# A change to a kernel

A Trainium2 kernel in Tile. Each change is traced through the code before it is run; then its result is given, and at the end why.

## The reference

~~~python
import numpy as np
import jax
import jax.numpy as jnp
def _softmax(x, axis=-1):
    return jax.nn.softmax(x, axis=axis)
def _gelu(x):
    return jax.nn.gelu(x, approximate=True)
def _silu(x):
    return jax.nn.silu(x)
def _sigmoid(x):
    return jax.nn.sigmoid(x)
def _layernorm(x, axis=-1, eps=1e-05):
    m = jnp.mean(x, axis=axis, keepdims=True)
    v = jnp.var(x, axis=axis, keepdims=True)
    return (x - m) / jnp.sqrt(v + eps)
def _scatter_add(tgt, idx, src, axis=0):
    return tgt.at[idx].add(src)
def _segment_sum(src, seg, n):
    return jax.ops.segment_sum(src, seg, n)
kernel_name = 'mk_cond_seq_d2_seqx_r4_95e627'
def setup_inputs(seed: int=0):
    np.random.seed(seed)
    _w = jnp.asarray
    def _rec_inputs():
        import jax
        import jax.numpy as jnp
        _rk = jax.random.key(seed)
        x = 1.648e-05 + 1 * jax.random.normal(jax.random.fold_in(_rk, 1), (4, 512, 288), jnp.float32)
        _lenS = 512 - jax.random.randint(jax.random.fold_in(_rk, 7), (4,), 0, max(1, 512 // 4) + 1, jnp.int32)
        _lenS2 = 512 - jax.random.randint(jax.random.fold_in(_rk, 8), (4,), 0, max(1, 512 // 4) + 1, jnp.int32)
        cond_1152 = 0.00914911 + 1.00357 * jax.random.normal(jax.random.fold_in(_rk, 11), (4, 288), jnp.float32)
        return (x, cond_1152)
    x, cond_1152 = _rec_inputs()
    def _L0_cond_setup():
        import jax, jax.numpy as jnp
        import numpy as np
        NUM_HEADS = 16
        NUM_EXPERTS = 4
        TOP_K = 2
        LN_EPS = 1e-06
        def _ln(h):
            mu = jnp.mean(h, axis=-1, keepdims=True)
            var = jnp.var(h, axis=-1, keepdims=True)
            return (h - mu) * jax.lax.rsqrt(var + LN_EPS)
        def _modulate(h, shift, scale):
            return h * (1.0 + scale[:, None, :]) + shift[:, None, :]
        key = jax.random.key(seed)
        ks = jax.random.split(key, 12)
        B, N, C = (8, 256, 288)
        H = 4 * C
        E = NUM_EXPERTS
        s = 0.02
        return {'x': jax.random.normal(ks[0], (B, N, C), jnp.float32), 'c': jax.random.normal(ks[1], (B, C), jnp.float32), 'w_adaln': jax.random.normal(ks[2], (C, 6 * C), jnp.float32) * s, 'b_adaln': jnp.zeros((6 * C,), jnp.float32), 'w_qkv': jax.random.normal(ks[3], (C, 3 * C), jnp.float32) * s, 'b_qkv': jnp.zeros((3 * C,), jnp.float32), 'w_proj': jax.random.normal(ks[4], (C, C), jnp.float32) * s, 'b_proj': jnp.zeros((C,), jnp.float32), 'w_gate': jax.random.normal(ks[5], (C, E), jnp.float32) * s, 'w1': jax.random.normal(ks[6], (E, C, H), jnp.float32) * s, 'b1': jnp.zeros((E, H), jnp.float32), 'w2': jax.random.normal(ks[7], (E, H, C), jnp.float32) * s, 'b2': jnp.zeros((E, C), jnp.float32)}
    _L0_cond_all = _L0_cond_setup()
    _L0_cond_in = {k: v for k, v in _L0_cond_all.items() if k in ('w_adaln', 'b_adaln', 'w_qkv', 'b_qkv', 'w_proj', 'b_proj', 'w_gate', 'w1', 'b1', 'w2', 'b2')}
    del _L0_cond_all
    def _L1_cond_setup():
        import jax, jax.numpy as jnp
        import numpy as np
        from jax.scipy.linalg import expm
        N, D, COND_DIM = (288, 64, 288)
        B, T = (16, 256)
        def _rotation(cond, W, b):
            v = jax.nn.silu(cond) @ W.T + b
            iu, ju = jnp.triu_indices(D, k=1)
            A = jnp.zeros((cond.shape[0], D, D), dtype=v.dtype)
            A = A.at[:, iu, ju].set(v).at[:, ju, iu].set(-v)
            return expm(A)
        key = jax.random.key(seed)
        k1, k2, k3, k4, k5 = jax.random.split(key, 5)
        x = jax.random.normal(k1, (B, T, N), dtype=jnp.float32)
        cond = jax.random.normal(k2, (B, COND_DIM), dtype=jnp.float32)
        P = jax.random.normal(k3, (N, D), dtype=jnp.float32)
        n_skew = D * (D - 1) // 2
        bound = 1.0 / np.sqrt(COND_DIM)
        W = jax.random.uniform(k4, (n_skew, COND_DIM), minval=-bound, maxval=bound, dtype=jnp.float32)
        b = jax.random.uniform(k5, (n_skew,), minval=-bound, maxval=bound, dtype=jnp.float32)
        return {'x': x, 'cond': cond, 'P': P, 'W': W, 'b': b}
    _L1_cond_all = _L1_cond_setup()
    _L1_cond_in = {k: v for k, v in _L1_cond_all.items() if k in ('P', 'W', 'b')}
    del _L1_cond_all
    return {'x': x, 'cond_1152': cond_1152, 'L0_cond_w_adaln': _L0_cond_in['w_adaln'], 'L0_cond_b_adaln': _L0_cond_in['b_adaln'], 'L0_cond_w_qkv': _L0_cond_in['w_qkv'], 'L0_cond_b_qkv': _L0_cond_in['b_qkv'], 'L0_cond_w_proj': _L0_cond_in['w_proj'], 'L0_cond_b_proj': _L0_cond_in['b_proj'], 'L0_cond_w_gate': _L0_cond_in['w_gate'], 'L0_cond_w1': _L0_cond_in['w1'], 'L0_cond_b1': _L0_cond_in['b1'], 'L0_cond_w2': _L0_cond_in['w2'], 'L0_cond_b2': _L0_cond_in['b2'], 'L1_cond_P': _L1_cond_in['P'], 'L1_cond_W': _L1_cond_in['W'], 'L1_cond_b': _L1_cond_in['b']}
def reference(x, cond_1152, L0_cond_w_adaln, L0_cond_b_adaln, L0_cond_w_qkv, L0_cond_b_qkv, L0_cond_w_proj, L0_cond_b_proj, L0_cond_w_gate, L0_cond_w1, L0_cond_b1, L0_cond_w2, L0_cond_b2, L1_cond_P, L1_cond_W, L1_cond_b):
    import jax
    import jax.numpy as jnp
    def _L0_cond_ref(x, c, w_adaln, b_adaln, w_qkv, b_qkv, w_proj, b_proj, w_gate, w1, b1, w2, b2):
        import jax, jax.numpy as jnp
        import numpy as np
        NUM_HEADS = 16
        NUM_EXPERTS = 4
        TOP_K = 2
        LN_EPS = 1e-06
        def _ln(h):
            mu = jnp.mean(h, axis=-1, keepdims=True)
            var = jnp.var(h, axis=-1, keepdims=True)
            return (h - mu) * jax.lax.rsqrt(var + LN_EPS)
        def _modulate(h, shift, scale):
            return h * (1.0 + scale[:, None, :]) + shift[:, None, :]
        B, N, C = x.shape
        nh = NUM_HEADS
        hd = C // nh
        mod = jax.nn.silu(c) @ w_adaln + b_adaln
        sh_msa, sc_msa, g_msa, sh_mlp, sc_mlp, g_mlp = jnp.split(mod, 6, axis=-1)
        h = _modulate(_ln(x), sh_msa, sc_msa)
        qkv = (h @ w_qkv + b_qkv).reshape(B, N, 3, nh, hd).transpose(2, 0, 3, 1, 4)
        q, k, v = (qkv[0], qkv[1], qkv[2])
        attn = jax.nn.softmax(jnp.einsum('bhqd,bhkd->bhqk', q, k) * hd ** (-0.5), axis=-1)
        o = jnp.einsum('bhqk,bhkd->bhqd', attn, v).transpose(0, 2, 1, 3).reshape(B, N, C)
        o = o @ w_proj + b_proj
        x = x + g_msa[:, None, :] * o
        xn = _modulate(_ln(x), sh_mlp, sc_mlp)
        xf = xn.reshape(-1, C)
        gate_logits = xf @ w_gate
        topk_logits, topk_idx = jax.lax.top_k(gate_logits, TOP_K)
        gates = jax.nn.softmax(topk_logits, axis=-1)
        cw = jnp.sum(jax.nn.one_hot(topk_idx, NUM_EXPERTS, dtype=xf.dtype) * gates[..., None], axis=1)
        hmid = jax.nn.gelu(jnp.einsum('tc,ech->eth', xf, w1) + b1[:, None, :], approximate=True)
        eo = jnp.einsum('eth,ehc->etc', hmid, w2) + b2[:, None, :]
        moe = jnp.einsum('te,etc->tc', cw, eo).reshape(B, N, C)
        return x + g_mlp[:, None, :] * moe
    def _L1_cond_ref(x, cond, P, W, b):
        import jax, jax.numpy as jnp
        import numpy as np
        from jax.scipy.linalg import expm
        N, D, COND_DIM = (288, 64, 288)
        B, T = (16, 256)
        def _rotation(cond, W, b):
            v = jax.nn.silu(cond) @ W.T + b
            iu, ju = jnp.triu_indices(D, k=1)
            A = jnp.zeros((cond.shape[0], D, D), dtype=v.dtype)
            A = A.at[:, iu, ju].set(v).at[:, ju, iu].set(-v)
            return expm(A)
        U, _ = jnp.linalg.qr(P)
        R = _rotation(cond, W, b)
        z = jnp.einsum('btn,nd->btd', x, U)
        z_rot = jnp.einsum('btd,bde->bte', z, R)
        x_rot = x + jnp.einsum('btd,nd->btn', z_rot - z, U)
        return x_rot
    x = _L0_cond_ref(x, cond_1152, L0_cond_w_adaln, L0_cond_b_adaln, L0_cond_w_qkv, L0_cond_b_qkv, L0_cond_w_proj, L0_cond_b_proj, L0_cond_w_gate, L0_cond_w1, L0_cond_b1, L0_cond_w2, L0_cond_b2)
    x = _L1_cond_ref(x, cond_1152, L1_cond_P, L1_cond_W, L1_cond_b)
    return x
~~~

## The kernel

This version passes the check below. Parts that the changes do not touch are left out, as marked.

~~~python
import math
from contextlib import ExitStack
import concourse.bass as bass
import concourse.tile as tile
from concourse import mybir
from concourse.bass import ds, ts
from concourse.masks import make_identity
from concourse._compat import with_exitstack
F32 = mybir.dt.float32
I32 = mybir.dt.int32
AF = mybir.ActivationFunctionType
ALU = mybir.AluOpType
# ... lines 13 to 22 left out
HALVES = 2
CAPS = (640, 576, 576, 512)
FIRST = (0, 640, 1216, 1792)
SLOTS = 2304
ROW = 288 + 2 * 4
# ... lines 28 to 52 left out
):
# ... lines 54 to 57 left out
    NT = N // P
# ... lines 59 to 61 left out
    E, _, H = w1.shape
    NF = H // P
    D = pT.shape[0]
    NV = br.shape[0]
# ... lines 66 to 170 left out
    with tc.tile_pool(name="skew", bufs=1, side="right") as skew, tc.tile_pool(
        name="ps_sk", bufs=1, space=PSUM
    ) as ps_sk:
        av = skew.tile([B, NV], F32, name="av")
        brs = skew.tile([B, NV], F32, name="brs")
        nc.sync.dma_start(out=brs, in_=br.partition_broadcast(B))
        NQ = 4
        QV = NV // NQ
        for i in range(NQ):
# ... lines 180 to 188 left out
            nc.vector.tensor_add(av[:, ts(i, QV)], pa, brs[:, ts(i, QV)])
# ... lines 190 to 196 left out
        um = skew.tile([D, B, D], F32, name="um")
        for b in range(B):
            nc.sync.dma_start(out=um[:, b, :], in_=up[b : b + 1])
        pt = ps_sk.tile([D, B, D], F32, name="pt")
        for b in range(B):
            nc.tensor.transpose(pt[:, b, :], um[:, b, :], ident[:D, :D])
        nc.vector.tensor_sub(A, um, pt)
# ... lines 204 to 475 left out
    with ExitStack() as s2:
# ... lines 477 to 481 left out
        dram = s2.enter_context(tc.tile_pool(name="dram", bufs=1, space=DRAM))
# ... lines 483 to 753 left out
):
# ... lines 755 to 758 left out
    NT = N // P
# ... lines 760 to 762 left out
    E, _, H = w1.shape
    NF = H // P
    D = pT.shape[0]
    NV = br.shape[0]
# ... lines 767 to 793 left out
    dram = ctx.enter_context(tc.tile_pool(name="dram", bufs=1, space=DRAM))
    slots = [dram.tile([SLOTS, ROW], F32, name=f"slots{h}") for h in range(HALVES)]
# ... lines 796 to 837 left out
    with ExitStack() as s1:
# ... lines 839 to 1003 left out
            nc.scalar.activation(
                dst[:, k, :],
                pt[:CC, :],
                AF.Identity,
                bias=modT[:, 2 * which, k, b : b + 1],
                scale=modT[:, 2 * which + 1, k, b : b + 1],
            )
        def clear_slots():
            def clear(h, i):
                nc.gpsimd.dma_start(out=slots[h][ts(i, P), :], in_=empty)
            return [
                lambda h=h, i=i: clear(h, i)
                for h in range(HALVES)
                for i in range(SLOTS // P)
            ]
        wg = rt.tile([P, E, C], F32, name="wg")
        def gate_vectors():
            rows = ada.tile([E, C], F32, name="wgrows")
            wgd = dram.tile([E, C], F32, name="wgd")
            def turn():
                pw = ps_m.tile([P, N], F32, tag="m", name="pwg")
                for k in range(NK):
                    nc.tensor.transpose(
                        pw[:E, ts(k, CC)], wgT[:, k, :], ident[:CC, :CC]
                    )
                nc.vector.tensor_copy(rows, pw[:E, :C])
            def spread():
                nc.sync.dma_start(out=wgd, in_=rows)
                nc.sync.dma_start(
                    out=wg.rearrange("p e c -> p (e c)"),
                    in_=wgd.rearrange("e c -> (e c)").partition_broadcast(P),
                )
            return [turn, spread]
        def other_modulation():
            rows = ada.tile([P, C], F32, name="modrows")
            mdr = dram.tile([4, B, C], F32, name="mdr")
            to = (gates[:, 0], modrow[:, 0], modrow[:, 1], gates[:, 1])
            def product():
                pr = ps_m.tile([P, N], F32, tag="m", name="pr")
                for k in range(NK):
                    for i in range(4):
                        nc.tensor.matmul(
                            pr[ts(i, HQ), :C],
                            scp[:, k, :],
                            wadb[:, k, ts(i, C)],
                            start=(k == 0),
                            stop=(k == NK - 1),
                        )
                nc.vector.tensor_add(rows, pr[:, :C], badr)
                one = rows[2 * HQ : 3 * HQ, :]
                nc.vector.tensor_scalar_add(one, one, 1.0)
            def spread():
                for i in range(4):
                    nc.sync.dma_start(out=mdr[i], in_=rows[i * HQ : i * HQ + B, :])
                    nc.sync.dma_start(out=to[i], in_=mdr[i].partition_broadcast(P))
            return [product, spread]
        def skew_matrices():
            width = NV // 4
            right.close()
            skew = right.enter_context(tc.tile_pool(name="skew", bufs=1, side="right"))
            um = skew.tile([D, B, D], F32, name="um")
            udr = dram.tile([D, B, D], F32, name="udr")
            wr = skew.tile([CC, NK, NV], F32, name="wr")
# ... lines 1067 to 1080 stand in the diff
                    )
            def product():
                pa = ps_m.tile([P, N], F32, tag="m", name="pa")
                for k in range(NK):
                    for i in range(4):
                        nc.tensor.matmul(
                            pa[ts(i, HQ), :width],
                            scp[:, k, :],
                            wr[:, k, ts(i, width)],
                            start=(k == 0),
                            stop=(k == NK - 1),
                        )
                nc.vector.tensor_add(row, pa[:, :width], brs)
            def stores(i, half):
                at, count = 0, 0
                for r in range(D - 1):
                    n = D - 1 - r
                    lo, hi = max(at, i * width), min(at + n, (i + 1) * width)
                    count += lo < hi
                    if lo < hi and count % 2 == half:
                        nc.sync.dma_start(
                            out=udr[r, :, ds(r + 1 + lo - at, hi - lo)],
                            in_=row[i * HQ : i * HQ + B, ds(lo - i * width, hi - lo)],
                        )
                    at += n
            def load():
                nc.sync.dma_start(out=um, in_=udr)
            def last():
                pt = ps_m.tile([P, N], F32, tag="m", name="ptA")
                for b in range(B):
                    nc.tensor.transpose(
                        pt[:D, ts(b, D)], um[:, b, :], ident[:D, :D]
                    )
                nc.vector.tensor_sub(
                    A.rearrange("p b d -> p (b d)"),
                    um.rearrange("p b d -> p (b d)"),
                    pt[:D, : B * D],
                )
                right.close()
            idle = [lambda: None]
            return (
                [loads]
                + idle * 2
                + [product]
                + [lambda i=i: stores(i // 2, i % 2) for i in range(8)]
                + [load]
                + idle * 2
                + [last]
            )
        def rotations():
            right.close()
            ep = right.enter_context(tc.tile_pool(name="ep", bufs=1, side="right"))
            fs = ep.tile([D, B], F32, name="fs")
            need = ep.tile([D, SQUARINGS_FAST, B], F32, name="need")
            shrink = ep.tile([D, B], F32, name="shrink")
            I4 = ep.tile([D, B, D], F32, name="I4")
            pw = ep.tile([D, 4, B, D], F32, name="pw")
            An = ep.tile([D, B, D], F32, name="An")
            X, Y = XY[:, 0], XY[:, 1]
            DEG = 4
            def flat(m):
                return m.rearrange("p b d -> p (b d)")
# ... lines 1143 to 1465 left out
        def normalize(n):
            b, g = divmod(n, NG)
            if g == 0:
                oTs[b] = rt.tile([P, NG, N], F32, tag="oT", name=f"oT{b}")
            oraw = rt.tile([P, N], F32, tag="oraw", name=f"oraw{n}", bufs=2)
            den = rt.tile([P, 2, N // HQ], F32, tag="den", name=f"den{n}", bufs=2)
            rr = rrows[n % 2]
            def first():
                nc.scalar.copy(oraw, avs[n])
                for h in range(4):
                    r = h * HQ + HD
                    nc.sync.dma_start(
                        out=den[ts(h, HQ), 0, :],
                        in_=oraw[r : r + 1, :].rearrange("o (p c) -> o p c", c=N // HQ),
                    )
            def reciprocals():
                nc.vector.reciprocal(den[:, 1, :], den[:, 0, :])
                nc.vector.tensor_reduce(stat[:, :, n : n + 1], den, AX.X, ALU.add)
                for h in range(4):
                    r = h * HQ + HD
                    nc.sync.dma_start(
                        out=rr[r : r + 1, :].rearrange("o (p c) -> o p c", c=N // HQ),
                        in_=den[ts(h, HQ), 1, :],
                    )
            def divide():
                rd = rt.tile([P, N], F32, tag="rd", name=f"rd{n}")
                nc.vector.stream_shuffle(rd, rr, [HD] * HQ)
                nc.vector.tensor_mul(oTs[b][:, g, :], oraw, rd)
            return first, reciprocals, divide
        def residual(b):
            gb = small.tile([P, C], F32, tag="gb", name=f"gb{b}", bufs=2)
            nc.gpsimd.tensor_tensor(gb, gates[:, 0, b, :], bp, ALU.mult)
            for t in range(NT):
                xt = xs[:, b * NT + t, :]
                nc.gpsimd.tensor_tensor(xt, xt, gb, ALU.add)
        def merge(b):
            def tile_of(t):
                po = ps_m.tile([P, C], F32, tag="m", name=f"po{b}{t}")
                for g in range(NG):
                    nc.tensor.matmul(
                        po,
                        oTs[b][:, g, ts(t, P)],
                        wp[:, g, :],
                        start=(g == 0),
                        stop=(g == NG - 1),
                    )
                xt = xs[:, b * NT + t, :]
                og = small.tile([P, C], F32, tag="og", name=f"og{b}{t}", bufs=2)
                nc.vector.tensor_mul(og, po, gates[:, 0, b, :])
                nc.vector.tensor_add(xt, xt, og)
            return [lambda t=t: tile_of(t) for t in range(NT)]
        def route(b):
            xr = rt.tile([P, NT, ROW], F32, tag="xr", name=f"xr{b}", bufs=B // HALVES)
            parts = statistics(b, 1)
            def norm():
                xh = normalized(b, 1, *parts)
                for t in range(NT):
                    nc.vector.tensor_mul(xh[:, t, :], xh[:, t, :], modrow[:, 1, b, :])
                    nc.vector.tensor_add(
                        xr[:, t, :C], xh[:, t, :], modrow[:, 0, b, :]
                    )
            return [norm] + choose(b, xr)
# ... lines 1528 to 1533 stand in the diff
            if b1 == 0:
                halves[h] = (
                    small.tile([P, 2, TH, E], F32, tag="kk", name=f"kk{h}", bufs=2),
                    small.tile([P, TH, 2, E], F32, tag="raw", name=f"raw{h}", bufs=2),
                    small.tile([P, TH, E], F32, tag="both", name=f"both{h}", bufs=2),
                    small.tile([P, TH + 1, E], F32, tag="sums", name=f"sums{h}", bufs=2),
                    [],
                )
            kk, raw, both, sums, xrs = halves[h]
            xrs.append(xr)
            k1, k2 = kk[:, 0, tiles, :], kk[:, 1, tiles, :]
            kept = []
            lg = small.tile([P, NT, E], F32, tag="lg", name=f"lg{b}")
            def logits(t):
                for e in range(E):
                    pr = small.tile([P, C], F32, tag="og", name=f"pl{b}{t}{e}", bufs=2)
                    nc.vector.scalar_tensor_tensor(
                        pr,
                        xr[:, t, :C],
                        1.0,
                        wg[:, e, :],
                        ALU.mult,
                        ALU.mult,
                        accum_out=lg[:, t, e : e + 1],
                    )
            def weights_of():
                def top(i, eq):
                    m = small.tile([P, NT], F32, tag=f"m{i}", name=f"m{i}{b}")
                    nc.vector.tensor_reduce(m, lg, AX.X, ALU.max)
                    nc.vector.tensor_tensor(
                        eq, lg, m.unsqueeze(2).to_broadcast([P, NT, E]), ALU.is_equal
                    )
                    nc.vector.tensor_mul(eq, eq, rank)
                    first = small.tile([P, NT], F32, tag=f"f{i}", name=f"f{i}{b}")
                    nc.vector.tensor_reduce(first, eq, AX.X, ALU.max)
                    nc.vector.tensor_tensor(
                        eq, eq, first.unsqueeze(2).to_broadcast([P, NT, E]), ALU.is_equal
                    )
                    return m
                m1 = top(1, k1)
                nc.vector.scalar_tensor_tensor(lg, k1, -3.0e38, lg, ALU.mult, ALU.add)
                m2 = top(2, k2)
                g2 = small.tile([P, NT], F32, tag="g2", name=f"g2{b}")
                nc.vector.tensor_sub(g2, m2, m1)
                nc.scalar.activation(g2, g2, AF.Exp)
                kept.append(g2)
            def gates_of():
                g2 = kept[0]
                g1 = small.tile([P, NT], F32, tag="g1", name=f"g1{b}")
                nc.vector.tensor_scalar_add(g1, g2, 1.0)
                nc.vector.reciprocal(g1, g1)
                nc.vector.tensor_mul(g2, g2, g1)
                nc.vector.tensor_add(both[:, tiles, :], k1, k2)
                if b1 == 0:
                    nc.vector.memset(sums[:, 0, :], 0.0)
                for t in range(b1 * NT, (b1 + 1) * NT):
                    nc.vector.tensor_add(sums[:, t + 1, :], sums[:, t, :], both[:, t, :])
                nc.vector.tensor_tensor(
                    raw[:, tiles, 1, :],
                    k2,
                    token2[:, tiles].unsqueeze(2).to_broadcast([P, NT, E]),
                    ALU.add,
# ... lines 1596 to 1605 left out
            def ranks_of():
                pc = ps_m.tile([P, N], F32, tag="m", name=f"pc{h}")
                pn = pc[:, TH * E : (TH + 1) * E]
                nc.tensor.matmul(
                    pc[:, : TH * E],
# ... lines 1611 to 1615 left out
                nc.tensor.matmul(
                    pc[:, : TH * E],
                    every,
                    sums[:, :TH, :].rearrange("p t e -> p (t e)"),
# ... lines 1620 to 1622 left out
                nc.tensor.matmul(pn, every, sums[:, TH, :], start=True, stop=True)
                def square(name):
                    return small.tile([P, E, E], F32, tag=name, name=f"{name}{h}", bufs=1)
                pos = small.tile([P, TH + 1, E], F32, tag="pos", name=f"pos{h}", bufs=1)
                nc.vector.tensor_copy(
                    pos.rearrange("p t e -> p (t e)"), pc[:, : (TH + 1) * E]
                )
                size = small.tile([P, E], F32, tag="size", name=f"size{h}", bufs=1)
                nc.vector.scalar_tensor_tensor(
                    size, pos[:, TH, :], float(E), tie, ALU.mult, ALU.add
# ... lines 1633 to 1651 left out
                        number[part, E : E + 1], number[part, half + 1 : half + 2]
                    )
                nc.vector.tensor_copy(brow[h], number)
                ends_ = small.tile([P, 2, E, E], F32, tag="ends", name=f"ends{h}", bufs=1)
                nc.vector.tensor_tensor(
                    ends_,
                    bounds,
                    has.rearrange("p r e -> p e r").unsqueeze(1).to_broadcast([P, 2, E, E]),
                    ALU.mult,
                )
                first_last = small.tile([P, 2, E], F32, tag="fl", name=f"fl{h}", bufs=1)
                nc.vector.tensor_reduce(first_last, ends_, AX.X, ALU.add)
                nc.vector.tensor_copy(lastslot[:, h], first_last[:, 1])
                nc.vector.tensor_add(nextslot[:, h], first_last[:, 0], pos[:, TH, :])
                kept.extend((pos, has, first_last[:, 0]))
            def by_rank():
                has = kept[2]
                of = small.tile([P, TH * 2, E, E], F32, tag="of", name=f"of{h}", bufs=1)
                nc.vector.tensor_tensor(
                    of,
                    raw.rearrange("p t k e -> p (t k) e")
                    .unsqueeze(2)
                    .to_broadcast([P, TH * 2, E, E]),
                    has.unsqueeze(1).to_broadcast([P, TH * 2, E, E]),
                    ALU.mult,
                )
                for i, xr_ in enumerate(xrs):
                    nc.vector.tensor_reduce(
                        xr_[:, :, C:],
                        of[:, ds(i * NT * 2, NT * 2)].rearrange(
                            "p (t k) r e -> p t (k r) e", k=2
                        ),
                        AX.X,
                        ALU.add,
                    )
                bias = small.tile([P, E, NF, E], F32, tag="bias", name=f"bias{h}", bufs=1)
                nc.vector.tensor_tensor(
                    bias,
                    b1s.rearrange("p e f -> p f e")
                    .unsqueeze(1)
                    .to_broadcast([P, E, NF, E]),
                    has.unsqueeze(2).to_broadcast([P, E, NF, E]),
                    ALU.mult,
                )
                nc.vector.tensor_reduce(b1r[:, h], bias, AX.X, ALU.add)
            def slots_of():
                pos, _, firsts = kept[1:]
                pos = pos[:, :TH, :]
                def all_(m):
                    return m.unsqueeze(1).to_broadcast([P, TH, E])
                nc.vector.tensor_tensor(pos, pos, all_(firsts), ALU.add)
                over = small.tile([P, 2, TH, E], F32, tag="over", name=f"over{h}", bufs=1)
                nc.vector.tensor_tensor(
                    over[:, 0], pos, all_(lastslot[:, h]), ALU.is_ge
                )
                nc.vector.scalar_tensor_tensor(
                    pos, over[:, 0], 1.0e6, pos, ALU.mult, ALU.add
                )
                nc.vector.tensor_tensor(
                    over, kk, pos.unsqueeze(1).to_broadcast([P, 2, TH, E]), ALU.mult
                )
                idx = small.tile([P, 2, TH], F32, tag="idx", name=f"idx{h}", bufs=1)
# ... lines 1714 to 1731 stand in the diff
                weights_of,
                gates_of,
            ] + ([ranks_of, by_rank, slots_of] if b1 == BH - 1 else [])
        NN = B * NG
        norm, turns, values = begin(0)
        shift_scale()
        norm()
        for piece in turns + project(0) + values:
            piece()
        ST = CAPS[0] // P
        NB = 2
        XROW = ROW - C + 3 * P
        TILES = (5, 5, 4, 4)
# ... lines 1745 to 1750 stand in the diff
            nc.sync.dma_start(out=xg[:, :n, : 2 * P], in_=rows[:, :, : 2 * P])
            for g in range(4):
                nc.sync.dma_start(
                    out=xg[:, :n, ds(2 * P + g * HQ, HQ)], in_=rows[:, :, 2 * P : C]
                )
            nc.sync.dma_start(out=xg[:, :n, 3 * P :], in_=rows[:, :, C:])
            return xg
        def take_slots(i, xg):
            h, r = divmod(i, E)
            n = TILES[r]
            weight = small.tile([P, ST], F32, tag="weight", name=f"weight{i}")
            place = small.tile([P, ST], I32, tag="place", name=f"place{i}")
            xgT = wx.tile([P, NK, CAPS[0]], F32, tag="xgT", name=f"xgT{i}")
            taken[i] = (weight, place, xgT)
            if r == 1:
                shared[h] = (
                    wx.tile([P, NK, 64], F32, tag="xgS", name=f"xgS{h}"),
                    wx.tile([P, NF, 64], F32, tag="hmS", name=f"hmS{h}"),
                )
            def ends():
                for to, at in ((weight, 3 * P), (place, 3 * P + E)):
                    if r == 1:
                        nc.scalar.copy(to[:, : n - 1], xg[:, : n - 1, at + r])
                        for half in range(2):
                            part = ts(half, P // 2)
                            nc.scalar.copy(
                                to[part, n - 1 : n], xg[part, n - 1, at + r + half : at + r + half + 1]
                            )
                    else:
                        nc.scalar.copy(to[:, :n], xg[:, :n, at + r])
                if r == 2:
                    nc.scalar.copy(xgT[:, :, :64], shared[h][0])
            def transpose(t):
                pt = ps_m.tile([P, NK, P], F32, tag="m", name=f"pt{i}{t}")
                for k in range(NK):
                    nc.tensor.transpose(pt[:, k, :], xg[:, t, ts(k, P)], ident)
                nc.scalar.copy(xgT[:, :, ds(t * P + (64 if r == 2 else 0), P)], pt)
                if r == 1 and t == n - 1:
                    nc.scalar.copy(shared[h][0], pt[:, :, 64:])
            return [ends] + [lambda t=t: transpose(t) for t in range(n)]
        shared = {}
        taken, wxs = {}, []
        def skew():
            beside[:0] = skew_matrices() + [exponentials]
        def exponentials():
            pieces = []
            for piece in rotations():
                pieces += [piece, lambda: None]
            beside[:0] = pieces
        def prefetch():
            wxs.append(
                ctx.enter_context(tc.tile_pool(name="wx", bufs=1, side="right"))
            )
        clears = clear_slots()
        def clear():
            for _ in range(HALVES * SLOTS // P // 4):
                clears.pop(0)()
        vectors = gate_vectors()
        beside = [lambda: None] + other_modulation() + vectors + [clear] * 4
        beside += [skew, prefetch]
        chain, basis = triangular()
        held, divides = [], {}
        def gather_oldest():
            n, t, es = held.pop(0)
# ... lines 1815 to 1818 left out
        def divide(n):
            if n in divides:
                divides[n].pop(0)()
        def column():
            chain.pop(0)()
        def also(step, *pieces):
            steps[step].extend(pieces)
        def routing(b):
            def start():
                norm, logits0, logits1, top, gates_, *end = route(b)
                also((1, 2), norm)
                also((1, 3), logits0)
                also((2, 0), logits1)
                also((2, 1), top)
                also((2, 2), gates_)
                if end:
                    also((3, 0), end[0])
                    also((3, 1), *end[1:])
            return start
        def beginning(b):
            def start():
                norm, turns, values = begin(b)
                also((2, 1), norm)
                also((2, 3), *turns[:2])
                also((3, 0), turns[2], values[0])
                also((3, 2), values[1])
                also((3, 3), *values[2:])
            return start
        for n in range(NN):
            b, g = divmod(n, NG)
            if g == 0:
                steps = {(i, t): [] for i in range(NG) for t in range(NT)}
                if b > 0:
                    merges = merge(b - 1)
                    also((0, 3), *merges[:2])
                    also((1, 1), *merges[2:], routing(b - 1))
                else:
                    for step in ((0, 3), (1, 1), (1, 2), (1, 3), (2, 0), (2, 2), (3, 1)):
                        also(step, column)
                if b + 1 < B:
                    also((1, 3), beginning(b + 1))
                also((0, 0), column)
                also((0, 1), column)
                also((1, 0), column)
                also((3, 2), column)
                also((3, 3), column)
                also((2, 3), lambda b=b: residual(b))
                for i in range(NG):
                    for t in (1, 2):
                        also((i, t), lambda n=n + i - 1: divide(n))
            if n + 1 < NN:
                query, key = project(n + 1)
                steps[g, int(g == 3)].insert(0, query)
                steps[g, 2].append(key)
            if n == NN - 1:
                wx = wxs[0]
                weights = [expert_weights(0)]
                xg0 = load_slots(0, a2, "hT", 1)
                takes = take_slots(0, xg0)
                also((3, 2), *takes[:3])
                also((3, 3), *takes[3:])
            for t in range(NT):
                held.append((n, t, weigh(n, t)))
                if len(held) > 1:
                    gather_oldest()
                for piece in steps[g, t]:
# ... lines 1885 to 1890 stand in the diff
            piece()
        last_merge = [
            lambda: divide(NN - 1),
            None,
            lambda: divide(NN - 1),
            None,
            *merge(B - 1),
        ]
    with ExitStack() as s2:
        ps_x = s2.enter_context(tc.tile_pool(name="ps_x", bufs=1, space=PSUM))
        turn_ = [0]
        def bank_pair(name):
            turn_[0] += 1
            if turn_[0] % 3:
                return ps_s.tile([P, 2, N], F32, tag="z", name=name)
            return ps_x.tile([P, 2, N], F32, tag="x", name=name)
        hp = s2.enter_context(tc.tile_pool(name="hp", bufs=2))
        fin = s2.enter_context(tc.tile_pool(name="fin", bufs=1))
        weights2 = [expert_weights2(0)]
        def second_bias(i, at):
            b2s = hp.tile([P, C], F32, tag="b2s", name=f"b2s{i}{at}", bufs=2)
            nc.gpsimd.indirect_dma_start(
                out=b2s,
                out_offset=None,
                in_=b2,
                in_offset=bass.IndirectOffsetOnAxis(
                    ap=brow[i // E][:, at : at + 1], axis=0
                ),
                bounds_check=E - 1,
                oob_is_err=False,
            )
            return b2s
        def subspace():
            for k in range(NK):
                pa = ps_m.tile([P, N], F32, tag="m", name=f"pu{k}")
                nc.tensor.matmul(
                    pa[:CC, : B * D],
                    uT[:D, ts(k, CC)],
                    XY[:, 0].rearrange("p b d -> p (b d)"),
                    start=True,
                    stop=True,
                )
                nc.vector.tensor_copy(
                    UR[:, k].rearrange("p b d -> p (b d)"), pa[:CC, : B * D]
                )
        def hidden(i):
            h, r = divmod(i, E)
            xgT = taken[i][2]
            w1s, w1r = weights[i]
            SB = CAPS[r] // NB
            hm = hp.tile([P, NF, CAPS[0]], F32, tag="hm", name=f"hm{i}", bufs=1)
            for f0 in range(0, NF, 2):
                phs = []
                for f in range(f0, min(f0 + 2, NF)):
                    ph = bank_pair(f"ph{i}{f}")
                    phs.append(ph)
                    for k in range(2):
                        for j in range(NB):
                            nc.tensor.matmul(
                                ph[:, j, :SB],
                                w1s[:, k, ts(f, P)],
                                xgT[:, k, ts(j, SB)],
# ... lines 1953 to 1979 left out
        def outputs(i):
# ... lines 1981 to 1999 left out
            for t, weight, place, b2s, parts in tiles:
# ... lines 2001 to 2017 left out
                nc.gpsimd.indirect_dma_start(
                    out=chosen[h],
                    out_offset=bass.IndirectOffsetOnAxis(
                        ap=place[:, t : t + 1], axis=0
                    ),
                    in_=y,
                    in_offset=None,
                    bounds_check=B * N // HALVES * 2 - 1,
                    oob_is_err=False,
# ... lines 2027 to 2084 left out
                b, t = divmod(2 * i, NT)
                nc.sync.dma_start(
                    out=out[b, ds(t * P, 2 * P), :].rearrange("(t p) c -> p t c", p=P),
                    in_=xi,
                )
            stages = (load, add, turn, project_, store)
            for n in range(len(pairs) + len(stages) - 1):
                for m in range(len(stages) - 1, -1, -1):
                    if 0 <= n - m < len(pairs):
                        stages[m](pairs[n - m])
                yield
        def all_fit():
            fit = fin.tile([P, 2, B * NG], F32, name="fit")
            for i, limit in enumerate((1.0e30, 1.0e20)):
                nc.vector.tensor_scalar(fit[:, i, :], stat[:, i, :], limit, None, ALU.is_lt)
            fits = fin.tile([P, 3], F32, name="fits")
            nc.vector.tensor_reduce(
                fits[:, 0:1], fit.rearrange("p i n -> p (i n)"), AX.X, ALU.add
            )
            room = fin.tile([P, HALVES, E], F32, name="room")
            nc.vector.tensor_tensor(
                room,
                nextslot,
                lastslot,
                ALU.is_le,
            )
            nc.vector.tensor_reduce(
                fits[:, 1:2], room.rearrange("p h e -> p (h e)"), AX.X, ALU.add
            )
            small_ = fin.tile([P, B + 1], F32, name="small_")
            nc.vector.tensor_scalar(
                small_, norms, THETA2 * 4.0**SQUARINGS_FAST, None, ALU.is_le
            )
            nc.vector.tensor_reduce(fits[:, 2:3], small_, AX.X, ALU.add)
            nc.vector.tensor_add(fits[:, 0:1], fits[:, 0:1], fits[:, 1:2])
            nc.vector.tensor_add(fits[:, 0:1], fits[:, 0:1], fits[:, 2:3])
            pf = ps_m.tile([P, N], F32, tag="m", name="pfit")
            nc.tensor.matmul(
                pf[:1, :1], fits[:, 0:1], every[:, 0:1], start=True, stop=True
            )
            nc.vector.tensor_scalar(
                flag,
                pf[:1, :1],
                float(P * (2 * B * NG + HALVES * E + B + 1)) - 0.5,
                None,
                ALU.is_lt,
            )
        hms, second = {}, {}
        half0 = finish(list(range(TT // HALVES // 2)))
        def last_routing():
            norm, *picks = route(B - 1)
            rest[:0] = [None, norm, *picks]
        ROUTING = 9
        rest = [*last_merge, last_routing] + chain
        ends = basis + [None, all_fit, subspace, None] + [lambda: next(half0, None)] * (TT // HALVES // 2 + 4)
        steps = HALVES * (E * NF + SLOTS // P)
        rest += [None] * (steps - ROUTING - len(rest) - len(ends)) + ends
        for i in range(HALVES * E):
            if i + 1 < HALVES * E:
                xg = load_slots(i + 1, hp, "xg", 1)
            r = i % E
            second[i] = [second_bias(i, at) for at in ((r, E) if r == 2 else (r,))]
# ... lines 2147 to 2152 stand in the diff
                take()
            for m, _ in enumerate(outputs(i)):
                if i + 1 < HALVES * E:
                    for _ in range(1 if m < 3 else 2):
                        if takes:
# ... lines 2158 to 2163 stand in the diff
            if piece:
                piece()
        for _ in finish(list(range(TT // HALVES // 2, TT // 2))):
            pass
def kernel_body(tc, *args):
    nc = tc.nc
    with tc.tile_pool(name="flagp", bufs=1) as flagp:
        flag = flagp.tile([1, 1], I32, name="flag")
        fast_path(tc, *args, flag)
        unfit = nc.values_load(flag[0:1, 0:1], min_val=0, max_val=1)
        with tc.If(unfit > 0):
            general_path(tc, *args)
_OUT = ((4, 512, 288), "float32")
def _laid_out(
    x,
    cond_1152,
    L0_cond_w_adaln,
    L0_cond_b_adaln,
    L0_cond_w_qkv,
    L0_cond_b_qkv,
    L0_cond_w_proj,
    L0_cond_b_proj,
    L0_cond_w_gate,
    L0_cond_w1,
    L0_cond_b1,
    L0_cond_w2,
    L0_cond_b2,
    L1_cond_P,
    L1_cond_W,
    L1_cond_b,
):
    import numpy as np
    C = 288
    w = np.asarray(L0_cond_w_qkv)
    wqk = np.zeros((C, 2, 16, 32), w.dtype)
    wqk[..., :HD] = w[:, : 2 * C].reshape(C, 2, 16, HD)
    b = np.asarray(L0_cond_b_qkv)
    bqk = np.zeros((2, 4, 4, 32), b.dtype)
    bqk[..., :HD] = b[: 2 * C].reshape(2, 4, 4, HD)
    bqk[1, :, :, HD] = 1.0
    wp = np.zeros((16, 32, C), np.asarray(L0_cond_w_proj).dtype)
    wp[:, :HD] = np.asarray(L0_cond_w_proj).reshape(16, HD, C)
    return {
        "x": x,
        "cT": np.asarray(cond_1152).T.reshape(3, 96, 4).transpose(1, 0, 2),
        "w_adaln": L0_cond_w_adaln,
        "b_adaln": L0_cond_b_adaln,
        "b_adalnT": np.asarray(L0_cond_b_adaln).reshape(6, 3, 96).transpose(2, 0, 1),
        "w_qk": wqk.reshape(C, 2, 512),
        "b_qk": bqk.reshape(2, 4, 128).transpose(2, 0, 1),
        "w_v": w[:, 2 * C :],
        "b_v": b[2 * C :],
        "w_proj": wp.reshape(4, 128, C),
        "b_proj": L0_cond_b_proj,
        "w_gate": np.asarray(L0_cond_w_gate).reshape(3, 96, 4).transpose(1, 0, 2),
        "w1": L0_cond_w1,
        "b1T": np.asarray(L0_cond_b1).reshape(4, 9, 128).transpose(2, 0, 1),
        "w2": L0_cond_w2,
        "b2": L0_cond_b2,
        "pT": np.asarray(L1_cond_P).T,
        "wrT": np.asarray(L1_cond_W).T,
        "br": L1_cond_b,
# ... lines 2226 to 2244 left out
~~~

## The check

Each version is built for the chip and then run in the instruction-level simulator with its race detector on. The run must end, and the outputs must be finite and agree with the reference within bounds. A version can fail by a data race, a semaphore race, a deadlock, NaN or inf, wrong values, a read of memory that it has not written, or a refusal by the build. The simulator fills memory that was never written with NaN and refuses most reads of bytes that still belong to an earlier tile. Tile gives a tile its slot at its first write; tiles of one tag take their slots in the order in which the code first writes them, while other ready work may be reordered; a deadlock over slots is found when the kernel is built.

## Change 1, to the kernel above

~~~diff
--- before.py
+++ after.py
@@ -1067,14 +1067,15 @@
             brs = skew.tile([P, width], F32, name="brs")
             row = skew.tile([P, width], F32, name="row")
             def loads():
-                nc.vector.memset(um, 0.0)
-                nc.sync.dma_start(out=udr, in_=um)
-                nc.vector.memset(brs, 0.0)
                 for i in range(4):
                     nc.sync.dma_start(
                         out=wr[:, :, ts(i, width)],
                         in_=wrT[:, ts(i, width)].rearrange("(k p) f -> p k f", p=CC),
                     )
+                nc.gpsimd.memset(um, 0.0)
+                nc.sync.dma_start(out=udr, in_=um)
+                nc.gpsimd.memset(brs, 0.0)
+                for i in range(4):
                     nc.sync.dma_start(
                         out=brs[i * HQ : i * HQ + B, :],
                         in_=br[ts(i, width)].partition_broadcast(B),
@@ -1528,6 +1529,10 @@
         BH = B // HALVES
         TH = BH * NT
         halves = {}
+        scatters = []
+        def scatter_next():
+            if scatters:
+                scatters.pop(0)()
         def choose(b, xr):
             h, b1 = divmod(b, BH)
             tiles = ds(b1 * NT, NT)
@@ -1714,18 +1719,20 @@
                 nc.vector.tensor_reduce(idx, over, AX.X, ALU.add)
                 where = small.tile([P, 2, TH], I32, tag="where", name=f"where{h}", bufs=2)
                 nc.vector.tensor_copy(where, idx)
-                for t in range(TH):
-                    for i in range(2):
-                        nc.gpsimd.indirect_dma_start(
-                            out=slots[h],
-                            out_offset=bass.IndirectOffsetOnAxis(
-                                ap=where[:, i, t : t + 1], axis=0
-                            ),
-                            in_=xrs[t // NT][:, t % NT, :],
-                            in_offset=None,
-                            bounds_check=SLOTS - 1,
-                            oob_is_err=False,
-                        )
+                def scatter(t, i):
+                    nc.gpsimd.indirect_dma_start(
+                        out=slots[h],
+                        out_offset=bass.IndirectOffsetOnAxis(
+                            ap=where[:, i, t : t + 1], axis=0
+                        ),
+                        in_=xrs[t // NT][:, t % NT, :],
+                        in_offset=None,
+                        bounds_check=SLOTS - 1,
+                        oob_is_err=False,
+                    )
+                scatters.extend(
+                    lambda t=t, i=i: scatter(t, i) for t in range(TH) for i in range(2)
+                )
             return [
                 lambda: (logits(0), logits(1)),
                 lambda: (logits(2), logits(3)),
@@ -1745,6 +1752,7 @@
         LOADED = (0, CAPS[0], FIRST[2] + 64, FIRST[3])
         def load_slots(i, pool, tag, bufs):
             h, r = divmod(i, E)
+            assert i not in (0, E) or not scatters
             n = TILES[r]
             xg = pool.tile([P, ST, XROW], F32, tag=tag, name=f"xg{i}", bufs=bufs)
             rows = slots[h][ds(LOADED[r], n * P), :].rearrange("(t p) c -> p t c", p=P)
@@ -1885,6 +1893,8 @@
                     piece()
                 if beside:
                     beside.pop(0)()
+                scatter_next()
+                scatter_next()
         while held:
             gather_oldest()
         for piece in beside:
@@ -2147,6 +2157,7 @@
             for _ in hidden(i):
                 if rest and (piece := rest.pop(0)):
                     piece()
+                scatter_next()
             if i + 1 < HALVES * E:
                 weights.append(expert_weights(i + 1))
                 take, *takes = take_slots(i + 1, xg)
@@ -2158,6 +2169,7 @@
                             takes.pop(0)()
                 if rest and (piece := rest.pop(0)):
                     piece()
+                scatter_next()
             if i + 1 < HALVES * E:
                 weights2.append(expert_weights2(i + 1))
         for piece in rest:
~~~

### Trace

1. The hunks, in order.
   - `loads()`: the four `wr` DMAs move ahead. The fills of `um` and `brs` go from `nc.vector.memset` to `nc.gpsimd.memset`, and the `brs` DMAs get a loop of their own.
   - A new list `scatters` and a helper `scatter_next`.
   - `slots_of` queues 16 closures instead of issuing 16 indirect DMAs. They touch `where` (bufs=2), `xr` (bufs=B//HALVES=2) and `slots[h]` in DRAM.
   - `load_slots` gains an assert for i=0 and i=E.
   - Two `scatter_next()` calls per step of the attention loop.
   - One `scatter_next()` per yield of `hidden`, and one per yield of `outputs`.

2. `loads()`: are the new operands legal? `um` is [64, 4, 64] fp32 and `brs` is [128, width] fp32, with NV = 64·63/2 = 2016 and width = 504. Both come from `skew.tile`, which is SBUF. The Trainium skill's GPSIMD page lists `memset` among that engine's operations and bars only PSUM, so both fills are legal.

3. Does each reader of these tiles still follow its writer? `udr` is written from `um` after the memset of `um`. The `brs` DMAs write rows `i * HQ : i * HQ + B` after the whole-tile memset of `brs`. Each pair is in code order on named tiles, so Tile draws the cross-engine RAW and WAW waits. The rows that the DMAs do not cover are still zeroed, so `nc.vector.tensor_add(row, pa[:, :width], brs)` reads no unwritten bytes. `wr` keeps all four column blocks: [0,504), [504,1008), [1008,1512), [1512,2016). The tiles carry separate names in a bufs=1 pool, so a new order of first writes makes none of them wait for another's slot. This hunk closes.

4. The closures: do they bind the right values? `lambda t=t, i=i: scatter(t, i)` freezes t and i. `h`, `xrs` and `where` belong to the particular calls of `choose` and `slots_of`. `xrs` is the list in `halves[h]`, holding both `xr` tiles of the half by then. TH = 2·4 = 8, so there are 16 closures: t=0 uses `xrs[0][:, 0, :]`, t=4 uses `xrs[1][:, 0, :]`, t=7 uses `xrs[1][:, 3, :]`. The indices are those of the removed loop.

5. Does half 0 drain before its `xr` slots are wanted again? `routing(1)` starts at (1,1) of b=2. `end[0]` goes to (3,0), while `by_rank` and `slots_of` go to (3,1). The two pops come after the pieces of the same step. The running count is 2 at (3,1), 4 at (3,2), 6 at (3,3); then in b=3, 8 at (0,0), 10 at (0,1), 12 at (0,2), 14 at (0,3), 16 at (1,0). `routing(2)` starts at (1,1) of b=3 and queues its `norm` for (1,2), where `xr2` is first written. It takes `xr0`'s slot after every scatter of `xr0` has been written in the code. No cycle over the slot forms, though the margin is small.

6. Could the values in `xr0`, `xr1` or `where0` change while queued? Their last writers are `norm` and `by_rank` for `xr`, and `tensor_copy(where, idx)` for `where`, all before the first pop. `where` has two buffers and one allocation per half, so `where1` takes the other slot. `idx` and `over` are bufs=1, but the closures do not read them.

7. Assert at i=0: `load_slots(0, a2, "hT", 1)` runs at n=15, the start of (3,0) of b=3. The list emptied at (1,0) of b=3, and half 1 is only routed by `last_routing` later. The assert holds. The read of `slots[0]` follows all 16 scatters in code order, so the RAW wait covers them. The clears come out of `beside` long before b=2.

8. Half 1: when does `slots_of` run? `rest` begins with `last_merge`, 4 entries plus merge's 4, so indices 0 to 7. `last_routing` is index 8. It inserts None, `norm` and seven picks (two logits pairs, `weights_of`, `gates_of`, `ranks_of`, `by_rank`, `slots_of`). These are indices 9 to 17, agreeing with `ROUTING = 9`. `slots_of` is pop 17.

9. Does the list empty before `load_slots(4)`? The yields of `hidden` are left out. The line `steps = HALVES * (E * NF + SLOTS // P)` counts NF = 9 per expert plus one per output tile, 18 per half. Expert 0 takes pops 0–13, expert 1 takes 14–26, expert 2 takes 27–40. `scatter_next()` follows the piece in the same trip, so the first scatter goes at pop 17 and the sixteenth at pop 32, inside expert 2's `hidden`. `load_slots(4)` is called at the head of i=3, before pop 41. The assert passes with eight trips to spare. If `hidden` gave only one yield per pair of f, it would fire; the printed count says otherwise.

10. Lifetimes and ordering in phase two: `route(B - 1)` already allocates `xr3` and its routing tiles there, so their pools are open. No later `xr` is requested, so holding the last two longer blocks nothing. The scatters now interleave on the GpSimd queue with `second_bias` and the `chosen[h]` scatters. DMA issue order is not completion order, as the Trainium skill's DMA page says, but the rows of `slots[1]` are ordered by Tile's tracking of that DRAM tile, and `b2s` and `chosen` are other buffers. `load_slots(1..3)` reads `slots[0]`, untouched by half 1.

11. Weighing: no fault follows from the printed lines. The riskiest new access is the queued read of `xr0` beside the first write of `xr2`; it is closed by the count reaching 16 at (1,0) before `norm` at (1,2). Next is the assert at i=4, resting on the yield count in `steps`. The forecast is that the build accepts this version and it computes the same values.

Verdict before the run: it passes the check (chance of passing: 86 in 100).

### Result

The version passed the check. It also gave the right result on a Trainium2 chip.

## Why change 1 passed

A near version produced NaN or inf:

~~~text
NonfiniteError: chosen0_87 has 11520 nan elements, 7.8125%
~~~

From that version to this one:

~~~diff
--- before.py
+++ after.py
@@ -1753,5 +1753,5 @@
         def load_slots(i, pool, tag, bufs):
             h, r = divmod(i, E)
-            assert i != E or not scatters, len(scatters)
+            assert i not in (0, E) or not scatters
             n = TILES[r]
             xg = pool.tile([P, ST, XROW], F32, tag=tag, name=f"xg{i}", bufs=bufs)
@@ -1894,4 +1894,5 @@
                 if beside:
                     beside.pop(0)()
+                scatter_next()
                 scatter_next()
         while held:
~~~

The weak point is the read of `slots[0]` by `load_slots(0, a2, "hT", 1)`, issued before the first step of n = 15. All 16 queued scatters of half 0 must stand earlier in the code, because Tile can only order that read after writes already traced. `slots_of` queues them at (3,1) of b = 2. With two `scatter_next()` calls per step, the counts are 2, 4, 6 in b = 2 and 8, 10, 12, 14, 16 from (0,0) to (1,0) of b = 3, eight steps before the load.

The near version has one call per step: three pops in b = 2 and twelve in b = 3 before (3,0), so 15. The sixteenth, t = 7 with i = 1, is traced after the load. Its assert checked the queue only at i = E, so nothing stopped the build at i = 0.

Its message fits: 11520 / 288 = 40 rows of `chosen0`, and 7.8125% means a region of 512 rows. Likely these are the 40 second choices of the last token tile that belong to the first-loaded expert. Their `place` never reached `xg`, so the output scatter never wrote those rows and the simulator's NaN remained. The message does not name the pair. The rule, write before read in traced order, is how Tile draws its waits; the message does not state it.

The trace in hindsight. Step 7 decided it: the list empties at (1,0) of b = 3, before the load at n = 15. Its words "half 1 is only routed by `last_routing` later" are too broad: `routing(2)` already runs from (1,1) of b = 3, but with an empty `end`, so only `last_routing` queues the scatters of half 1. Step 5 is false in "though the margin is small": only the first eight closures (t = 0 to 3) read `xr0`, and the eighth pops at (0,0), six steps before `norm` at (1,2). Step 11 therefore ranks that slot as riskiest where the near run shows `slots[0]` was. The count in step 9 rests on the left-out yields of `hidden` and `outputs`; the build passing the assert at i = 4 settles that the list was empty there. The other counts hold: 16 closures, `slots_of` at pop 17, last scatter at pop 32, eight trips spare.

To carry over. When a block of DRAM scatters is deferred into a queue drained a few per step, count the pops up to each traced read of that DRAM tile, and check that any assert on the empty queue covers every such first read.
